# A change to a kernel

A Trainium2 kernel in raw Bass. Each change is traced through the code before it is run; then its result is given, and at the end why.

## The inputs

From the reference program:

~~~python
kernel_name = 'mk_conv_seq_d2_conv_nchw256_r2_9fb0ec'
_drawn_inputs = setup_inputs
def setup_inputs(seed: int=0):
    np.random.seed(seed)
    _w = jnp.asarray
    def _rec_inputs():
        import jax
        import jax.numpy as jnp
        _gk = jax.random.key(seed)
        x = 7.22e-05 + 1 * jax.random.normal(jax.random.fold_in(_gk, 1), (8, 128, 32, 32), jnp.float32)
        return x
    x = _rec_inputs()
    def _L0_conv_setup():
        import jax, jax.numpy as jnp
        import numpy as np
        C = 128
        C_BAR = C // 8
        key = jax.random.key(seed)
        ks = jax.random.split(key, 8)
        B, H, W = (8, 32, 32)
        s = lambda fan_in: 1.0 / np.sqrt(fan_in)
        x = jax.random.normal(ks[0], (B, C, H, W), dtype=jnp.float32)
        Wf = jax.random.normal(ks[1], (C_BAR, C), dtype=jnp.float32) * s(C)
        bf = jax.random.normal(ks[2], (C_BAR,), dtype=jnp.float32) * 0.01
        Wg = jax.random.normal(ks[3], (C_BAR, C), dtype=jnp.float32) * s(C)
        bg = jax.random.normal(ks[4], (C_BAR,), dtype=jnp.float32) * 0.01
        Wh = jax.random.normal(ks[5], (C, C), dtype=jnp.float32) * s(C)
        bh = jax.random.normal(ks[6], (C,), dtype=jnp.float32) * 0.01
        gamma = jnp.full((1,), 0.5, dtype=jnp.float32)
        return {'x': x, 'Wf': Wf, 'bf': bf, 'Wg': Wg, 'bg': bg, 'Wh': Wh, 'bh': bh, 'gamma': gamma}
    _L0_conv_all = _L0_conv_setup()
    _L0_conv_in = {k: v for k, v in _L0_conv_all.items() if k in ('Wf', 'bf', 'Wg', 'bg', 'Wh', 'bh', 'gamma')}
    del _L0_conv_all
    def _L1_conv_setup():
        import jax, jax.numpy as jnp
        import numpy as np
        NUM_GROUPS = 32
        NUM_FEATURES = 128
        EPS = 1e-05
        key = jax.random.key(seed)
        x = jax.random.normal(key, (32, NUM_FEATURES, 32, 32), dtype=jnp.float32)
        gamma = jnp.ones((NUM_FEATURES,), jnp.float32)
        beta = jnp.zeros((NUM_FEATURES,), jnp.float32)
        return {'x': x, 'gamma': gamma, 'beta': beta}
    _L1_conv_all = _L1_conv_setup()
    _L1_conv_in = {k: v for k, v in _L1_conv_all.items() if k in ('gamma', 'beta')}
    del _L1_conv_all
    return {'x': x, 'L0_conv_Wf': _L0_conv_in['Wf'], 'L0_conv_bf': _L0_conv_in['bf'], 'L0_conv_Wg': _L0_conv_in['Wg'], 'L0_conv_bg': _L0_conv_in['bg'], 'L0_conv_Wh': _L0_conv_in['Wh'], 'L0_conv_bh': _L0_conv_in['bh'], 'L0_conv_gamma': _L0_conv_in['gamma'], 'L1_conv_gamma': _L1_conv_in['gamma'], 'L1_conv_beta': _L1_conv_in['beta']}
def setup_inputs(seed=0):
    import zlib
    import numpy as np
    out = dict(_drawn_inputs(seed))
    spreads = {'L1_conv_gamma': (1.0, 0.2), 'L1_conv_beta': (0.0, 0.1)}
    factors = {'L0_conv_bf': 5.102, 'L0_conv_bg': 8.0, 'L0_conv_bh': 3.777}
    for name, (base, spread) in spreads.items():
        noise = np.random.default_rng([zlib.crc32(name.encode()), seed]).standard_normal(out[name].shape)
        drawn = base * np.exp(spread * noise) if base else spread * noise
        out[name] = jnp.asarray(drawn.astype(out[name].dtype))
    for name, factor in factors.items():
        out[name] = (out[name] * factor).astype(out[name].dtype)
    return out
~~~

## The kernel

This version passes the check below.

~~~python
from contextlib import ExitStack
import numpy as np
import concourse.bass as bass
from concourse import mybir
F32 = mybir.dt.float32
F32R = mybir.dt.float32r
BF16 = mybir.dt.bfloat16
U32 = mybir.dt.uint32
ALU = mybir.AluOpType
ACT = mybir.ActivationFunctionType
AX_X = mybir.AxisListType.X
P = 128
BANK = 512
E_SLOTS = 4
PARTNERS = 3
NORM_FLOOR = 1e-12
GN_EPS = 1e-5
WARM_UPS = 8
WFG, BFG, NMASK, GAMMA, GNG, GNB, WHT = 0, 128, 129, 130, 131, 132, 133
BH, IDENT, IOTA, WIDE = WHT + 128, WHT + 256, WHT + 384, WHT + 512
def build(nc, x, wide, out):
    B, C, N = x.shape
    T = N // P
    H = N // BANK
    KP = 4 * 16
    assert C == P and B % 2 == 0 and T % E_SLOTS == 0
    with ExitStack() as ctx:
        def sb(name, shape, dt=F32):
            return ctx.enter_context(nc.sbuf_tensor(name, shape, dt))
        def ps(name, shape):
            return ctx.enter_context(nc.psum_tensor(name, shape, F32))
        def sem(name):
            return ctx.enter_context(nc.semaphore(name))
        x_all = sb("x_all", [P, B, N])
        y_all = sb("y_all", [P, B, N])
        x_cur = sb("x_cur", [P, N])
        wd = sb("wd", [P, WIDE])
        warm = sb("warm", [P, BANK], BF16)
        fg32 = sb("fg32", [P, N])
        fg_neg = sb("fg_neg", [P, N], F32R)
        f_parts = [sb(f"f_parts{i}", [P, N], F32R) for i in range(2)]
        g_parts = [sb(f"g_parts{i}", [P, N], F32R) for i in range(2)]
        values = [sb(f"values{i}", [P, T, P]) for i in range(2)]
        probs = [sb(f"probs{i}", [P, N]) for i in range(E_SLOTS)]
        vnorm = [sb(f"vnorm{i}", [P, P]) for i in range(E_SLOTS)]
        nmax = sb("nmax", [P, T])
        rsum = sb("rsum", [P, T])
        rinv = sb("rinv", [P, T])
        squares = sb("squares", [P, N])
        y_cur = sb("y_cur", [P, N])
        yT = sb("yT", [P, T, 2 * P], F32R)
        gram_high = sb("gram_high", [P, P])
        gram_rows = sb("gram_rows", [P, P])
        sums = sb("sums", [P, H, B])
        last_sq = sb("last_sq", [P, H])
        stats = sb("stats", [P, 2 * B])
        nsq = sb("nsq", [P, B])
        rnorm = sb("rnorm", [P, B])
        mhalf = sb("mhalf", [P, B])
        cos = sb("cos", [P, P])
        half_cos = sb("half_cos", [P, P])
        half_mean = sb("half_mean", [P, P])
        nabs = sb("nabs", [P, P])
        top = sb("top", [P, 8])
        top_at = sb("top_at", [P, 8], U32)
        top_f = sb("top_f", [P, 8])
        member = [sb(f"member{i}", [P, P]) for i in range(PARTNERS)]
        memberT = sb("memberT", [P, P])
        mom = sb("mom", [P, 2 * B])
        msq = sb("msq", [P, B])
        var = sb("var", [P, B])
        inv = sb("inv", [P, B])
        scl = sb("scl", [P, B])
        msc = sb("msc", [P, B])
        shf = sb("shf", [P, B])
        s_ps = [ps(f"s_ps{i}", [P, N]) for i in range(2)]
        o_ps = ps("o_ps", [P, N])
        w_ps = ps("w_ps", [P, N])
        head_in = [sem("head_in0"), sem("head_in1")]
        x_in = [sem("x_in0"), sem("x_in1")]
        table_in = sem("table_in")
        wfg_in = sem("wfg_in")
        const_in = sem("const_in")
        cur_in = sem("cur_in")
        warm_set = sem("warm_set")
        halves_set = sem("halves_set")
        zeros_set = sem("zeros_set")
        fg_proj = sem("fg_proj")
        fg_copied = sem("fg_copied")
        neg_ready = sem("neg_ready")
        g_ready = sem("g_ready")
        f_ready = sem("f_ready")
        f_head = sem("f_head")
        v_proj = sem("v_proj")
        v_ready = sem("v_ready")
        scores = sem("scores")
        max_ready = sem("max_ready")
        exp_done = sem("exp_done")
        rinv_ready = sem("rinv_ready")
        vn_ready = sem("vn_ready")
        probs_used = sem("probs_used")
        y_ready = sem("y_ready")
        y_kept = sem("y_kept")
        sq_ready = sem("sq_ready")
        sums_ready = sem("sums_ready")
        nsq_ready = sem("nsq_ready")
        rnorm_ready = sem("rnorm_ready")
        yT_made = sem("yT_made")
        yT_high = sem("yT_high")
        yT_ready = sem("yT_ready")
        gram_made = sem("gram_made")
        gram_half = sem("gram_half")
        gram_scaled = sem("gram_scaled")
        gram_turned = sem("gram_turned")
        gram_added = sem("gram_added")
        half_turned = sem("half_turned")
        tail = sem("tail")
        member_T = sem("member_T")
        memberT_ready = sem("memberT_ready")
        mom_made = sem("mom_made")
        var_ready = sem("var_ready")
        inv_ready = sem("inv_ready")
        shift_ready = sem("shift_ready")
        v_out = sem("v_out")
        a_out = sem("a_out")
        stored = sem("stored")
        ident = wd[:, IDENT:IDENT + P]
        halves = [slice(h * BANK, (h + 1) * BANK) for h in range(H)]
        TH = T // H
        L = B - 1
        ACT_IMAGES = [b for b in range(B) if b % 3 == 2]
        VEC_IMAGES = [b for b in range(B) if b % 3 != 2]
        def image(stack, b):
            return stack[:, bass.ds(b, 1), :].rearrange("p a n -> p (a n)")
        def run_stages(engine, stage):
            stage(0, 0, first=True, previous=False, turn=False)
            stage(1, 1, turn=False)
            with engine.Fori(0, B // 2 - 2) as i:
                stage(2 * i + 2, 0, x_count=16 * i + 32)
                stage(2 * i + 3, 1, x_count=16 * i + 32)
            stage(B - 2, 0, load_ahead=False, x_count=8 * B)
            stage(B - 1, 1, project=False)
        block = ctx.enter_context(nc.Block())
        @block.sync
        def _(sp):
            def load(b, par):
                sp.dma_start(x_all[:, b, :], x[b]).then_inc(x_in[par], 16)
            def stage(b, par, first=False, previous=True, turn=True, project=True, load_ahead=True, x_count=16):
                if project:
                    sp.wait_ge(v_proj, H * (b + 1))
                    sp.wait_ge(x_in[1 - par], x_count)
                    sp.dma_start(x_cur[:, :], x_all[:, b + 1, :]).then_inc(cur_in, 16)
                    if load_ahead:
                        load(b + 2, par)
                if previous:
                    sp.wait_ge(y_ready, H * b)
                    sp.dma_start(y_all[:, b - 1, :], y_cur[:, :]).then_inc(y_kept, 16)
            for h in range(H):
                sp.dma_start(x_all[:, 0, halves[h]], x[0][:, halves[h]]).then_inc(head_in[h], 16)
            load(1, 1)
            run_stages(sp, stage)
            for n, b in enumerate(VEC_IMAGES):
                sp.wait_ge(v_out, n + 1)
                sp.dma_start(out[b], y_all[:, b, :]).then_inc(stored, 16)
            sp.wait_ge(stored, 16 * B)
        @block.gpsimd
        def _(pool):
            nc.gpsimd.memset(mhalf[:, :], -0.5).then_inc(halves_set, 1)
            pool.wait_ge(halves_set, 1)
            def parts_f(b):
                for h in range(H):
                    pool.wait_ge(neg_ready, H * b + h + 1)
                    if b >= 2:
                        pool.wait_ge(scores, T * (b - 1))
                    nc.gpsimd.tensor_tensor(f_parts[b % 2][0:KP, halves[h]], fg32[0:KP, halves[h]],
                                            fg_neg[0:KP, halves[h]].bitcast(F32), ALU.add).then_inc(f_ready, 1)
            for b in range(B):
                if b == 0:
                    parts_f(1)
                if b + 2 < B:
                    parts_f(b + 2)
                if b < L:
                    pool.wait_ge(sq_ready, b + 1)
                else:
                    pool.wait_ge(sums_ready, 1)
                nc.gpsimd.tensor_scalar(nsq[:, b:b + 1], stats[:, b + B:b + B + 1], NORM_FLOOR ** 2, None,
                                        ALU.max).then_inc(nsq_ready, 1)
                pool.wait_ge(nsq_ready, b + 1)
                nc.gpsimd.tensor_tensor(rnorm[:, b:b + 1], nsq[:, b:b + 1], mhalf[:, 0:1],
                                        ALU.pow).then_inc(rnorm_ready, 1)
            pool.wait_ge(table_in, 1)
            pool.wait_ge(var_ready, 1)
            nc.gpsimd.tensor_tensor(inv[:, :], var[:, :], mhalf[:, :], ALU.pow).then_inc(inv_ready, 1)
        @block.scalar
        def _(act):
            act.dma_start(wd[:, 0:WHT], wide[:, 0:WHT]).then_inc(wfg_in, 16)
            act.dma_start(wd[:, WHT:WIDE], wide[:, WHT:WIDE]).then_inc(const_in, 16)
            act.wait_ge(halves_set, 1)
            nc.scalar.activation(inv[:, 0:1], mhalf[:, 0:1], ACT.Exp).then_inc(table_in, 1)
            def copy_fg(b, h):
                act.wait_ge(fg_proj, H * b + h + 1)
                nc.scalar.activation(fg32[:, halves[h]], w_ps[:, halves[h]], ACT.Identity,
                                     bias=wd[:, BFG:BFG + 1]).then_inc(fg_copied, 1)
                act.wait_ge(fg_copied, H * b + h + 1)
                nc.scalar.activation(fg_neg[:, halves[h]], fg32[:, halves[h]], ACT.Copy,
                                     scale=wd[:, NMASK:NMASK + 1]).then_inc(neg_ready, 1)
            def exp(g, t, fresh=False):
                act.wait_ge(max_ready, g + 1)
                if not fresh:
                    act.wait_ge(probs_used, g + 1 - E_SLOTS)
                nc.scalar.activation(probs[t % E_SLOTS][:, :], s_ps[t % 2][:, :], ACT.Exp,
                                     bias=nmax[:, t % T:t % T + 1],
                                     accum_out=rsum[:, t % T:t % T + 1]).then_inc(exp_done, 1)
            def stage(b, par, first=False, previous=True, turn=True, project=True, load_ahead=True, x_count=16):
                for t in range(T):
                    if project or t + 2 < T:
                        exp(b * T + t + 2, t + 2, fresh=first and t + 2 < E_SLOTS)
                    if t == 0 and previous:
                        act.wait_ge(y_ready, H * b)
                        nc.scalar.activation(squares[:, :], y_cur[:, :], ACT.Square,
                                             accum_out=stats[:, bass.ds(b - 1 + B, 1)]).then_inc(sq_ready, 1)
                    if t == 1 and project:
                        act.wait_ge(g_ready, H * (b + 1))
                        if first:
                            act.wait_ge(f_head, H)
                        else:
                            act.wait_ge(f_ready, H * b)
                        copy_fg(b + 1, 0)
                    if t == 2 and project:
                        copy_fg(b + 1, 1)
                    if t == 3 and previous:
                        act.wait_ge(yT_made, b)
                        nc.scalar.activation(yT[:, :, 0:P], w_ps[:, :].rearrange("p (t c) -> p t c", c=P),
                                             ACT.Copy).then_inc(yT_high, 1)
            act.wait_ge(wfg_in, 16)
            for h in range(H):
                copy_fg(0, h)
            exp(0, 0, fresh=True)
            exp(1, 1, fresh=True)
            run_stages(act, stage)
            act.wait_ge(y_ready, H * L + 1)
            nc.scalar.activation(squares[:, halves[0]], y_all[:, L, halves[0]], ACT.Square,
                                 accum_out=last_sq[:, 0:1]).then_inc(sq_ready, 1)
            act.wait_ge(gram_made, L)
            for h in range(H):
                act.wait_ge(yT_made, L + 1 + h)
                nc.scalar.activation(yT[:, h * TH:(h + 1) * TH, 0:P],
                                     s_ps[h][:, halves[0]].rearrange("p (t c) -> p t c", c=P),
                                     ACT.Copy).then_inc(yT_high, 1)
            act.wait_ge(y_ready, H * B)
            nc.scalar.activation(squares[:, halves[1]], y_all[:, L, halves[1]], ACT.Square,
                                 accum_out=last_sq[:, 1:2]).then_inc(sq_ready, 1)
            act.wait_ge(shift_ready, 1)
            act.wait_ge(y_kept, 16 * L)
            for n, b in enumerate(ACT_IMAGES):
                nc.scalar.activation(y_all[:, b, :], y_all[:, b, :], ACT.Identity, bias=shf[:, b:b + 1],
                                     scale=scl[:, b:b + 1]).then_inc(a_out, 1)
                act.wait_ge(a_out, n + 1)
                act.dma_start(out[b], y_all[:, b, :]).then_inc(stored, 16)
        @block.vector
        def _(dve):
            def row_max(g, t):
                dve.wait_ge(scores, g + 1)
                nc.vector.reduce_max(nmax[:, t % T:t % T + 1], s_ps[t % 2][:, :], AX_X,
                                     negate=True).then_inc(max_ready, 1)
            def normalise_values(g, t, par, fresh=False):
                dve.wait_ge(exp_done, g + 1)
                nc.vector.reciprocal(rinv[:, t:t + 1], rsum[:, t:t + 1]).then_inc(rinv_ready, 1)
                dve.wait_ge(rinv_ready, g + 1)
                if not fresh:
                    dve.wait_ge(probs_used, g + 1 - E_SLOTS)
                nc.vector.tensor_scalar(vnorm[t % E_SLOTS][:, :], values[par][:, t, :], rinv[:, t:t + 1], None,
                                        ALU.mult).then_inc(vn_ready, 1)
            def parts(to, rows, columns, done):
                nc.vector.tensor_tensor(to[0:KP, columns], fg32[rows, columns], fg_neg[rows, columns].bitcast(F32),
                                        ALU.add).then_inc(done, 1)
            f_rows, g_rows = slice(0, KP), slice(KP, P)
            def add_value_bias(b, par, h, source):
                dve.wait_ge(v_proj, H * b + h + 1)
                bias = wd[:, BH:BH + P].rearrange("p (a c) -> p a c", a=1).to_broadcast([P, TH, P])
                nc.vector.tensor_tensor(values[par][:, h * TH:(h + 1) * TH, :],
                                        source[:, halves[h]].rearrange("p (t c) -> p t c", c=P),
                                        bias, ALU.add).then_inc(v_ready, 1)
            def residual(b, first):
                dve.wait_ge(probs_used, T * (b + 1))
                if not first:
                    dve.wait_ge(y_kept, 16 * b)
                    dve.wait_ge(sq_ready, b)
                    dve.wait_ge(yT_made, b)
                for h in range(H):
                    nc.vector.scalar_tensor_tensor(y_cur[:, halves[h]], o_ps[:, halves[h]], wd[:, GAMMA:GAMMA + 1],
                                                   image(x_all, b)[:, halves[h]], ALU.mult, ALU.add,
                                                   accum_out=sums[:, h, bass.ds(b, 1)]).then_inc(y_ready, 1)
            def low_part(tiles, source):
                nc.vector.tensor_tensor(yT[:, tiles, P:2 * P], source.rearrange("p (t c) -> p t c", c=P),
                                        yT[:, tiles, 0:P].bitcast(F32), ALU.subtract).then_inc(yT_ready, 1)
            def scale_gram(b, product):
                dve.wait_ge(gram_made, b + 1)
                dve.wait_ge(rnorm_ready, b + 1)
                nc.vector.tensor_scalar(gram_high[:, :], product[:, 0:P], rnorm[:, bass.ds(b, 1)], 0.5,
                                        ALU.mult, ALU.mult).then_inc(gram_half, 1)
                dve.wait_ge(gram_half, b + 1)
                nc.vector.scalar_tensor_tensor(gram_rows[:, :], product[:, P:2 * P], rnorm[:, bass.ds(b, 1)],
                                               gram_high[:, :], ALU.mult, ALU.add).then_inc(gram_scaled, 1)
            def add_gram(b, turned):
                dve.wait_ge(gram_turned, b + 1)
                dve.wait_ge(gram_added, b + 1)
                nc.vector.scalar_tensor_tensor(half_cos[:, :], turned, rnorm[:, bass.ds(b, 1)], half_cos[:, :],
                                               ALU.mult, ALU.add).then_inc(gram_added, 1)
            def stage(b, par, first=False, previous=True, turn=True, project=True, load_ahead=True, x_count=16):
                for t in range(T):
                    if t == 0 and previous:
                        residual(b - 1, first=not turn)
                    if project or t + 2 < T:
                        row_max(b * T + t + 2, t + 2)
                    if project or t + 1 < T:
                        normalise_values(b * T + t + 1, (t + 1) % T, par if t + 1 < T else 1 - par,
                                         fresh=first and t + 1 < E_SLOTS)
                    if t == 1 and turn:
                        add_gram(b - 2, w_ps[:, BANK:BANK + P])
                    if t == 0 and turn:
                        scale_gram(b - 2, w_ps)
                    if t in (2, 3) and project:
                        dve.wait_ge(neg_ready, H * (b + 1) + t - 1)
                        parts(g_parts[1 - par], g_rows, halves[t - 2], g_ready)
                    if t in (4, 5) and previous:
                        h = t - 4
                        dve.wait_ge(yT_high, b)
                        low_part(slice(h * TH, (h + 1) * TH), w_ps[:, halves[h]])
                    if t in (6, 7) and project:
                        add_value_bias(b + 1, 1 - par, t - 6, w_ps)
            nc.vector.memset(warm[:, :], 0.0).then_inc(warm_set, 1)
            for i in range(2):
                nc.vector.memset(f_parts[i][KP:P, :].bitcast(F32), 0.0).then_inc(zeros_set, 1)
                nc.vector.memset(g_parts[i][KP:P, :].bitcast(F32), 0.0).then_inc(zeros_set, 1)
            nc.vector.memset(half_cos[:, :], 0.0).then_inc(gram_added, 1)
            dve.wait_ge(wfg_in, 16)
            for h in range(H):
                dve.wait_ge(neg_ready, h + 1)
                parts(g_parts[0], g_rows, halves[h], g_ready)
                if h == 0:
                    parts(f_parts[0], f_rows, halves[0], f_head)
            parts(f_parts[0], f_rows, halves[1], f_head)
            row_max(0, 0)
            row_max(1, 1)
            dve.wait_ge(const_in, 16)
            for h in range(H):
                add_value_bias(0, 0, h, o_ps)
            normalise_values(0, 0, 0, fresh=True)
            run_stages(dve, stage)
            dve.wait_ge(probs_used, T * B)
            for h in range(H):
                nc.vector.scalar_tensor_tensor(y_all[:, L, halves[h]], o_ps[:, halves[h]], wd[:, GAMMA:GAMMA + 1],
                                               x_all[:, L, halves[h]], ALU.mult, ALU.add,
                                               accum_out=sums[:, h, L:L + 1]).then_inc(y_ready, 1)
            scale_gram(L - 1, w_ps)
            for h in range(H):
                dve.wait_ge(yT_high, L + 1 + h)
                low_part(slice(h * TH, (h + 1) * TH), s_ps[h][:, halves[0]])
            add_gram(L - 1, w_ps[:, BANK:BANK + P])
            dve.wait_ge(sq_ready, L + 2)
            nc.vector.tensor_tensor(stats[:, 2 * B - 1:2 * B], last_sq[:, 0:1], last_sq[:, 1:2],
                                    ALU.add).then_inc(sums_ready, 1)
            dve.wait_ge(y_ready, H * B)
            nc.vector.tensor_tensor(stats[:, 0:B], sums[:, 0, :], sums[:, 1, :], ALU.add).then_inc(sums_ready, 1)
            scale_gram(L, o_ps)
            add_gram(L, o_ps[:, BANK:BANK + P])
            steps = [0]
            def step(instruction):
                steps[0] += 1
                instruction.then_inc(tail, 1)
                dve.wait_ge(tail, steps[0])
            dve.wait_ge(gram_added, B + 1)
            step(nc.vector.tensor_scalar(half_mean[:, :], half_cos[:, :], 1.0 / B, None, ALU.mult))
            dve.wait_ge(half_turned, 1)
            step(nc.vector.scalar_tensor_tensor(cos[:, :], s_ps[0][:, BANK:BANK + P], 1.0 / B, half_mean[:, :],
                                                ALU.mult, ALU.add))
            step(nc.vector.scalar_tensor_tensor(nabs[:, :], cos[:, :], -1.0, cos[:, :], ALU.mult, ALU.min))
            step(nc.vector.max(top[:, :], nabs[:, :]))
            step(nc.vector.max_index(top_at[:, :], top[:, :], nabs[:, :]))
            step(nc.vector.tensor_copy(top_f[:, :], top_at[:, :]))
            for k in range(PARTNERS):
                step(nc.vector.scalar_tensor_tensor(member[k][:, :], wd[:, IOTA:IOTA + P], top_f[:, k + 1:k + 2],
                                                    ident if k == 0 else member[k - 1][:, :],
                                                    ALU.is_equal, ALU.add))
            dve.wait_ge(member_T, 1)
            nc.vector.tensor_copy(memberT[:, :], w_ps[:, 0:P]).then_inc(memberT_ready, 1)
            dve.wait_ge(mom_made, 1)
            step(nc.vector.tensor_scalar(mom[:, :], o_ps[:, 0:2 * B], 1.0 / ((PARTNERS + 1) * N), None, ALU.mult))
            step(nc.vector.tensor_tensor(msq[:, :], mom[:, 0:B], mom[:, 0:B], ALU.mult))
            nc.vector.scalar_tensor_tensor(var[:, :], mom[:, B:2 * B], GN_EPS, msq[:, :], ALU.add,
                                           ALU.subtract).then_inc(var_ready, 1)
            dve.wait_ge(inv_ready, 1)
            step(nc.vector.tensor_scalar(scl[:, :], inv[:, :], wd[:, GNG:GNG + 1], None, ALU.mult))
            step(nc.vector.tensor_tensor(msc[:, :], mom[:, 0:B], scl[:, :], ALU.mult))
            nc.vector.tensor_scalar(shf[:, :], msc[:, :], -1.0, wd[:, GNB:GNB + 1], ALU.mult,
                                    ALU.add).then_inc(shift_ready, 1)
            dve.wait_ge(shift_ready, 1)
            dve.wait_ge(y_kept, 16 * L)
            for b in VEC_IMAGES:
                nc.vector.tensor_scalar(y_all[:, b, :], y_all[:, b, :], scl[:, b:b + 1], shf[:, b:b + 1],
                                        ALU.mult, ALU.add).then_inc(v_out, 1)
        @block.tensor
        def _(pe):
            def keep_warm(to):
                for _ in range(WARM_UPS):
                    nc.tensor.matmul(to[:, halves[0]], warm[:, 0:P], warm[:, :], start=True, stop=True)
            def project_fg(b, h):
                return nc.tensor.matmul(w_ps[:, halves[h]], wd[:, WFG:WFG + P], image(x_all, b)[:, halves[h]],
                                        start=True, stop=True)
            def project_values(source, to):
                for t in range(T):
                    last = nc.tensor.matmul(to[:, t * P:(t + 1) * P], source[:, t * P:(t + 1) * P],
                                            wd[:, WHT:WHT + P], start=True, stop=True)
                    if t % TH == TH - 1:
                        last.then_inc(v_proj, 1)
            def score(t, par):
                for h in halves:
                    last = nc.tensor.matmul(s_ps[t % 2][:, h], f_parts[par][:, t * P:(t + 1) * P],
                                            g_parts[par][:, h], start=True, stop=True)
                last.then_inc(scores, 1)
            def attend(g, t, after=None):
                pe.wait_ge(vn_ready, g + 1)
                for h in range(H):
                    if after is not None:
                        pe.wait_ge(y_ready, H * (after - 1) + h + 1)
                    last = nc.tensor.matmul(o_ps[:, halves[h]], vnorm[t % E_SLOTS][:, :],
                                            probs[t % E_SLOTS][:, halves[h]],
                                            start=(t == 0), stop=(t == T - 1))
                last.then_inc(probs_used, 1)
            def transposes(source, to, tiles, first=0):
                for t in tiles:
                    last = nc.tensor.transpose(to[:, (t - first) * P:(t - first + 1) * P], source[:, t * P:(t + 1) * P], ident)
                last.then_inc(yT_made, 1)
            def gram(to, tiles):
                for t in tiles:
                    last = nc.tensor.matmul(to[:, 0:2 * P], yT[:, t, 0:P], yT[:, t, :], start=(t == 0),
                                            stop=(t == T - 1))
                return last
            def turn_gram(b, to):
                pe.wait_ge(gram_scaled, b + 1)
                nc.tensor.transpose(to, gram_rows[:, :], ident).then_inc(gram_turned, 1)
            def stage(b, par, first=False, previous=True, turn=True, project=True, load_ahead=True, x_count=16):
                for t in range(T):
                    if project or t + 2 < T:
                        pe.wait_ge(exp_done, b * T + t + 1)
                        if t + 2 == T:
                            pe.wait_ge(g_ready, H * (b + 2))
                            pe.wait_ge(f_ready, H * b + 1)
                        if t == 2:
                            if first:
                                pe.wait_ge(f_head, H)
                            else:
                                pe.wait_ge(f_ready, H * b)
                        score((t + 2) % T, par if t + 2 < T else 1 - par)
                    if first and t == 0:
                        keep_warm(w_ps)
                    if t == 1 and turn:
                        turn_gram(b - 2, w_ps[:, BANK:BANK + P])
                    attend(b * T + t, t, b if t == 0 and previous else None)
                    if t == 1 and project:
                        if first:
                            pe.wait_ge(fg_copied, H)
                        pe.wait_ge(x_in[1 - par], x_count)
                        for h in range(H):
                            if h == 1 and turn:
                                pe.wait_ge(gram_added, b)
                            project_fg(b + 1, h).then_inc(fg_proj, 1)
                    if t == 3 and previous:
                        if project:
                            pe.wait_ge(fg_copied, H * (b + 2))
                        else:
                            pe.wait_ge(gram_added, b)
                        transposes(y_cur, w_ps, range(T))
                    if t == 5 and project:
                        if previous:
                            pe.wait_ge(yT_ready, H * b)
                        else:
                            pe.wait_ge(fg_copied, 2 * H)
                        pe.wait_ge(cur_in, 16 * (b + 1))
                        project_values(x_cur, w_ps)
                if previous:
                    if project:
                        pe.wait_ge(v_ready, H * (b + 2))
                    pe.wait_ge(yT_ready, H * b)
                    gram(w_ps, range(T)).then_inc(gram_made, 1)
            pe.wait_ge(warm_set, 1)
            keep_warm(o_ps)
            pe.wait_ge(wfg_in, 16)
            for h in range(H):
                pe.wait_ge(head_in[h], 16)
                project_fg(0, h).then_inc(fg_proj, 1)
            pe.wait_ge(const_in, 16)
            project_values(x_all[:, 0, :], o_ps)
            pe.wait_ge(zeros_set, 4)
            pe.wait_ge(g_ready, H)
            pe.wait_ge(f_head, 1)
            score(0, 0)
            score(1, 0)
            keep_warm(w_ps)
            run_stages(pe, stage)
            for h in range(H):
                pe.wait_ge(y_ready, H * L + 1 + h)
                transposes(y_all[:, L, :], s_ps[h], range(h * TH, (h + 1) * TH), first=h * TH)
                if h == 0:
                    turn_gram(L - 1, w_ps[:, BANK:BANK + P])
            for h in range(H):
                pe.wait_ge(yT_ready, H * L + 1 + h)
                last = gram(o_ps, range(h * TH, (h + 1) * TH))
            last.then_inc(gram_made, 1)
            turn_gram(L, o_ps[:, BANK:BANK + P])
            pe.wait_ge(gram_added, B + 1)
            nc.tensor.transpose(s_ps[0][:, BANK:BANK + P], half_cos[:, :], ident).then_inc(half_turned, 1)
            pe.wait_ge(tail, 6 + PARTNERS)
            nc.tensor.transpose(w_ps[:, 0:P], member[PARTNERS - 1][:, :], ident).then_inc(member_T, 1)
            pe.wait_ge(memberT_ready, 1)
            pe.wait_ge(sums_ready, 2)
            nc.tensor.matmul(o_ps[:, 0:2 * B], memberT[:, :], stats[:, :], start=True, stop=True).then_inc(mom_made, 1)
def kernel(x, L0_conv_Wf, L0_conv_bf, L0_conv_Wg, L0_conv_bg, L0_conv_Wh, L0_conv_bh, L0_conv_gamma,
           L1_conv_gamma, L1_conv_beta):
    import concourse.bacc as bacc
    from concourse.bass_utils import run_bass_kernel_spmd
    f32 = np.float32
    a = {k: np.asarray(v) for k, v in locals().items() if k.startswith(("x", "L"))}
    B, C, Hh, Ww = a["x"].shape
    CB = a["L0_conv_Wf"].shape[0]
    wide = np.zeros((P, WIDE), f32)
    wide[:, WFG:WFG + P] = np.concatenate([a["L0_conv_Wf"].T] * 4 + [a["L0_conv_Wg"].T] * 4, axis=1)
    wide[:, WHT:WHT + P] = a["L0_conv_Wh"].T
    wide[:, BH:BH + P] = a["L0_conv_bh"][None, :]
    wide[:, IDENT:IDENT + P] = np.eye(P, dtype=f32)
    wide[:, IOTA:IOTA + P] = np.arange(P, dtype=f32)[None, :]
    wide[:, BFG] = np.concatenate([a["L0_conv_bf"]] * 4 + [a["L0_conv_bg"]] * 4)
    low = np.repeat(np.array([0, 1, 0, 1, 0, 0, 1, 1], f32), CB)
    wide[:, NMASK] = np.where(low > 0, f32(-1), f32(0))
    wide[:, GAMMA] = a["L0_conv_gamma"][0]
    wide[:, GNG] = a["L1_conv_gamma"]
    wide[:, GNB] = a["L1_conv_beta"]
    arrays = {"x_dram": np.ascontiguousarray(a["x"].reshape(B, C, Hh * Ww)), "wide_dram": wide}
    nc = bacc.Bacc("TRN2", target_bir_lowering=False, num_devices=1)
    args = [nc.dram_tensor(k, v.shape, F32, kind="ExternalInput").ap() for k, v in arrays.items()]
    args.append(nc.dram_tensor("out_dram", (B, C, Hh * Ww), F32, kind="ExternalOutput").ap())
    build(nc, *args)
    r = run_bass_kernel_spmd(nc, [arrays], core_ids=[0])
    return r.results[0]["out_dram"].reshape(B, C, Hh, Ww)
~~~

## The check

Each version is built for the chip and then run in the instruction-level simulator with its race detector on. The run must end, and the outputs must be finite and agree with the reference within bounds. A version can fail by a data race, a semaphore race, a deadlock, NaN or inf, wrong values, a read of memory that it has not written, or a refusal by the build. The simulator fills memory that was never written with NaN and refuses most reads of bytes that still belong to an earlier tile. The race detector takes semaphore waits and drains, with what follows from them, as order. Queue order serves between TensorE's matmuls and transposes, except in the row-tile case below; on another engine it does not order a compute instruction's write after an earlier compute instruction's read, whatever the distance. It also counts as data races, when nothing orders them, two engines on one PSUM bank and 32-partition quadrant, reads included; two matmuls from different row tiles of one tiling mode into one bank and quadrant; and two Pool instructions in which different Q7 cores both read or both write the same 16 partitions, the cores being counted from each operand's start partition. A wait on an engine's compute instruction covers its earlier compute instructions. Most reads of SBUF or PSUM bytes last written under another tensor's name are refused, padding included.

## Change 1, to the kernel above

~~~diff
--- before.py
+++ after.py
@@ -311,13 +311,13 @@
                 for t in range(T):
                     if t == 0 and previous:
                         residual(b - 1, first=not turn)
+                    if t == 2 and turn:
+                        add_gram(b - 2, w_ps[:, BANK:BANK + P])
                     if project or t + 2 < T:
                         row_max(b * T + t + 2, t + 2)
                     if project or t + 1 < T:
                         normalise_values(b * T + t + 1, (t + 1) % T, par if t + 1 < T else 1 - par,
                                          fresh=first and t + 1 < E_SLOTS)
-                    if t == 1 and turn:
-                        add_gram(b - 2, w_ps[:, BANK:BANK + P])
                     if t == 0 and turn:
                         scale_gram(b - 2, w_ps)
                     if t in (2, 3) and project:
@@ -408,12 +408,11 @@
             def project_fg(b, h):
                 return nc.tensor.matmul(w_ps[:, halves[h]], wd[:, WFG:WFG + P], image(x_all, b)[:, halves[h]],
                                         start=True, stop=True)
-            def project_values(source, to):
-                for t in range(T):
+            def project_values(source, to, h):
+                for t in range(h * TH, (h + 1) * TH):
                     last = nc.tensor.matmul(to[:, t * P:(t + 1) * P], source[:, t * P:(t + 1) * P],
                                             wd[:, WHT:WHT + P], start=True, stop=True)
-                    if t % TH == TH - 1:
-                        last.then_inc(v_proj, 1)
+                last.then_inc(v_proj, 1)
             def score(t, par):
                 for h in halves:
                     last = nc.tensor.matmul(s_ps[t % 2][:, h], f_parts[par][:, t * P:(t + 1) * P],
@@ -455,9 +454,9 @@
                         score((t + 2) % T, par if t + 2 < T else 1 - par)
                     if first and t == 0:
                         keep_warm(w_ps)
+                    attend(b * T + t, t, b if t == 0 and previous else None)
                     if t == 1 and turn:
                         turn_gram(b - 2, w_ps[:, BANK:BANK + P])
-                    attend(b * T + t, t, b if t == 0 and previous else None)
                     if t == 1 and project:
                         if first:
                             pe.wait_ge(fg_copied, H)
@@ -473,15 +472,16 @@
                             pe.wait_ge(gram_added, b)
                         transposes(y_cur, w_ps, range(T))
                     if t == 5 and project:
-                        if previous:
-                            pe.wait_ge(yT_ready, H * b)
-                        else:
-                            pe.wait_ge(fg_copied, 2 * H)
                         pe.wait_ge(cur_in, 16 * (b + 1))
-                        project_values(x_cur, w_ps)
+                        for h in range(H):
+                            if previous:
+                                pe.wait_ge(yT_ready, H * (b - 1) + h + 1)
+                            else:
+                                pe.wait_ge(fg_copied, 2 * H)
+                            project_values(x_cur, w_ps, h)
                 if previous:
                     if project:
-                        pe.wait_ge(v_ready, H * (b + 2))
+                        pe.wait_ge(v_ready, H * (b + 1) + 1)
                     pe.wait_ge(yT_ready, H * b)
                     gram(w_ps, range(T)).then_inc(gram_made, 1)
             pe.wait_ge(warm_set, 1)
@@ -491,7 +491,8 @@
                 pe.wait_ge(head_in[h], 16)
                 project_fg(0, h).then_inc(fg_proj, 1)
             pe.wait_ge(const_in, 16)
-            project_values(x_all[:, 0, :], o_ps)
+            for h in range(H):
+                project_values(x_all[:, 0, :], o_ps, h)
             pe.wait_ge(zeros_set, 4)
             pe.wait_ge(g_ready, H)
             pe.wait_ge(f_head, 1)
~~~

### Trace

1. The diff, hunk by hunk.
 - Vector `stage`: `add_gram(b - 2, ...)` moves from the end of t==1 to the front of t==2, before `row_max`. It reads `w_ps[:, 512:640]` (second bank), waits on `gram_turned` and adds to `gram_added`.
 - `project_values` takes `h` and runs four tiles per call with one `v_proj` increment each.
 - Tensor `stage`: `turn_gram` at t==1 goes after `attend` instead of before it.
 - At t==5, `cur_in` is waited for first; then each half waits on `yT_ready` at `H * (b - 1) + h + 1`, or on `fg_copied` 4 in stage 0.
 - Before `gram`, the `v_ready` wait falls from `H * (b + 2)` to `H * (b + 1) + 1`.
 - The prologue calls `project_values` twice into `o_ps`.

 Sizes: B=8, T=8, H=2, TH=4. `w_ps` is two 2 KiB banks: columns 0-511 are bank 0, 512-1023 bank 1.

2. Does moving `add_gram` and `turn_gram` close a cycle? Stage 2, by hand.
 - Vector t=0: residual(1), `row_max(18)`, normalise 17, `scale_gram(0)`, giving `gram_scaled` 1.
 - Tensor t=1: score(3) gives `scores` 20, then `attend(17)` needs `vn_ready` 18, which is Vector's t=0. Then `turn_gram(0)` needs `gram_scaled` 1, also t=0. It gives `gram_turned` 1.
 - `project_fg(3,0)` is issued, then `if h == 1 and turn: pe.wait_ge(gram_added, b)` needs 2.
 - The memset gave 1, and `add_gram(0)` gives 2 at Vector's t=2. To get there Vector needs only `row_max(19)` (`scores` 20, already issued) and normalise 18 (`exp_done` 19, from Scalar's t=0 exp, which needs `max_ready` 19 from Vector's t=0).
 - Now Vector's t=2 order matters. `row_max(20)` waits for `scores` 21, which the tensor queue issues at its t=2, behind the `gram_added` wait. Because `add_gram` stands before that `row_max`, it runs first.

 The cycle that the other order would have made is absent.

3. The Scalar side of the same place. At t=1, exp 19 needs `max_ready` 20 (Vector t=1), then `copy_fg(b+1,0)` needs `fg_proj` 7, issued before the `gram_added` wait. At t=2, exp 20 needs `max_ready` 21, after `add_gram`; then `copy_fg(.,1)` needs the second projection. Vector's `parts` at t=2 needs `neg_ready` from the first copy. Everything advances. Stage 7 has no projection: transposes at t==3 wait `gram_added` 7, given by `add_gram(5)` at Vector's t=2, which needs nothing from tensor t=3. No hang there either.

4. Is bank 0 safe when `project_fg(b+1,0)` overwrites the gram product? `scale_gram` reads `product[:, 0:P]` and `product[:, P:2 * P]`; `gram_scaled` comes from the second reader. `turn_gram` waits for it, and still precedes `project_fg` in the tensor queue. Bank 1: `add_gram` reads while the tensor engine may write only bank 0; the second projection waits for `gram_added` b. The Trainium skill's PSUM page puts a collision at one bank and quadrant, so different banks are clear.

5. Do the per-half `yT_ready` values name the right increments? Stage b handles image b-1, two increments each. Stage 1: halves give 1 and 2; the waits are 2·0+0+1=1 and 2. Stage 4: 7 and 8, against 2·3+1=7 and 8. Stage 6, the last projecting one: 11 and 12. At the first value, `low_part` for bank 0 has finished, and it ran only after `yT_high` b, i.e. after Scalar's copy of both banks. So projecting tiles 0-3 into bank 0 meets only Vector reading bank 1. Tiles 4-7 wait for the second. All increments come from Vector in order, so no wait has two possible sources.

6. Can that split hang? Tensor t=5 has already issued score and `attend(5)`. Vector's t=5 `low_part` needs `row_max(7)` (score issued at tensor t=5) and normalise 6 (exp from Scalar t=4). Neither needs the projections. `cur_in` comes from SP, which needs `v_proj` 2(b+1), given in the previous stage. Closed.

7. `v_proj` totals: two per image, as before, at tiles 3 and 7; in the prologue 1 and 2. SP overwrites `x_cur` after `v_proj` 2(b+1), both halves of the previous projection. `add_value_bias(b+1, h)` waits 2(b+1)+h+1. Consistent. In stage 0 both halves wait `fg_copied` 4, so Scalar has read both banks.

8. The lowered wait before `gram`. Image b+1's first half takes `v_ready` to 2(b+1)+1: stage 1 gives 5, stage 6 gives 15. `gram` writes `to[:, 0:2 * P]`, columns 0-255, bank 0 only. The bias add that may still run reads columns 512-1023 of bank 1. Different banks, so the gram write is allowed.

9. But who then orders that bank-1 read before the next bank-1 write? The next writer is `turn_gram(b-1)` in stage b+1, into `w_ps[:, BANK:BANK + P]`. It waits for `gram_scaled`, incremented by Vector at t=0 of stage b+1, later on that queue than `add_value_bias(b+1, 1)` at t=7; a wait on an engine's compute instruction covers its earlier compute instructions. Stages 2 to 7 all have `turn`. Stage 1 has none: stage 0 never had the `v_ready` wait, and `project_fg(2, ·)` follows `attend(9)`, waiting `vn_ready` 10 from Vector's stage-1 t=0, also past the bias add. Ordered in every stage.

10. Did anything else lean on the old `v_ready` wait? `values[1 - par]` is read by Vector's own normalise, which waits `rinv_ready` of a reciprocal queued after the bias add, so the write has completed (the Trainium skill's VectorE page warns that the engine's drain alone would not make this safe; the semaphore does). `values` overwritten at t=6: old readers signalled `vn_ready`, the tensor engine waited for them in `attend`, then gave `v_proj`. `gram` still waits `yT_ready` 2b, so both high and low parts are there.

11. `gram_rows` and `gram_high`: rewritten at t=0 of the next stage. `add_gram` at t=2 has waited `gram_turned`, so the transpose has read `gram_rows`, and it had waited `gram_scaled`, so the reader of `gram_high` is finished. `half_cos`: `add_gram` waits `gram_added` b-1, its own previous write. The tail's calls keep their text and places, with `turn_gram(6)` and `gram_added` 8 and 9 still in step.

12. Values: same tiles, same weights, same sums; each accumulation group in bank 0 remains uninterrupted by another matmul there. No new buffer or operand kind appears.

13. Forecast: the riskiest new access is `gram` writing beside the unfinished second-half bias add. `to[:, 0:2 * P]` keeps it in bank 0, and `pe.wait_ge(gram_scaled, b + 1)` guards the later bank-1 write. The deadlock risk is closed by `add_gram` standing before `row_max` at t==2. No fault was found; a pass is expected.

Verdict before the run: it passes the check (chance of passing: 94 in 100).

### Result

The version passed the check.

## Why change 1 passed

A near version deadlocked:

~~~text
DeadlockException: Deadlock detected!
simulate(): machine quiescent with 7 timeline(s) still parked — deadlock:
  Core 0: DVE waits for PE, PE waits for DVE.
  The program has branches, so an instruction said to be still to come may never run.
  Core 0: DVE is stuck at I-813 (TensorReduce, kernel.py:264): scores (Sem119) is 20 and must be >= 21. PE I-1464 (Matmult, kernel.py:418) adds 1 on each pass of its loop, and PE is stuck in that loop at I-1964; 29 more instructions would add to it.
[cut]
~~~

From that version to this one:

~~~diff
--- before.py
+++ after.py
@@ -312,4 +312,6 @@
                     if t == 0 and previous:
                         residual(b - 1, first=not turn)
+                    if t == 2 and turn:
+                        add_gram(b - 2, w_ps[:, BANK:BANK + P])
                     if project or t + 2 < T:
                         row_max(b * T + t + 2, t + 2)
@@ -317,6 +319,4 @@
                         normalise_values(b * T + t + 1, (t + 1) % T, par if t + 1 < T else 1 - par,
                                          fresh=first and t + 1 < E_SLOTS)
-                    if t == 2 and turn:
-                        add_gram(b - 2, w_ps[:, BANK:BANK + P])
                     if t == 0 and turn:
                         scale_gram(b - 2, w_ps)
~~~

The place most easily broken is the ring between the Tensor and Vector queues in stage 2. After `turn_gram(0)` and `project_fg(3, 0)`, Tensor stops at `pe.wait_ge(gram_added, b)`, which needs 2. The memset gave 1; `add_gram(0)` gives the second.

Vector's next `row_max(20)` needs `scores` 21, issued only at Tensor's t=2, behind that wait. Here `add_gram` stands in front of that `row_max`. To reach it Vector needs only `row_max(19)` (`scores` 20, already issued) and normalise 18, so the ring stays open.

The near version had the same `add_gram` after `row_max` and `normalise_values`. Its message fits: Vector stuck at a TensorReduce with `scores` 20, needing 21, and "DVE waits for PE, PE waits for DVE". The printed part of the message does not name I-1964, but Vector at `row_max(20)` has already given `vn_ready` 18 and `gram_scaled` 1, so the only wait on Vector left to Tensor there is `gram_added`. The rule comes from the code: each queue issues in order, so a wait holds everything behind it.

The lowered `v_ready` wait holds too. `gram` writes columns 0-255, bank 0, while the remaining bias add reads bank 1. `gram_scaled`, or `vn_ready` 10 in stage 1, guards the next bank-1 write; the PSUM page of the Trainium skill states the bank rule.

The trace in hindsight. The forecast was right. Step 2 decided it, finding the cycle that the other order would have made and the line order that prevents it; the near version's run stopped at the very count it used, `scores` 20 against 21. Steps 8 and 9 closed the relaxed `v_ready` wait by bank and by the next bank-1 writer. The recounts agree: `scores` 20, `vn_ready` 18, `fg_proj` 7, `gram_added` 7 in stage 7 and 9 at the end, `yT_ready` 11 and 12, `v_ready` 5 and 15. No step rested on left-out lines. The pass settles the doubts on deadlock, bank overlap and values in the simulator; nothing was run on a chip.

To carry over. When a producer of a semaphore is moved later in one engine's queue, list each wait now standing before it and check that none needs work queued behind the consumer's wait on the other engine. When a wait is lowered to half a buffer, find the next writer of the other bank and the wait that orders it.
